# A change to a kernel

A Trainium2 kernel in raw Bass. Each change is traced through the code before it is run; then its result is given, and at the end why.

## The kernel

This version passes the check below. Parts that the changes do not touch are left out, as marked.

~~~python
from contextlib import ExitStack
import concourse.bass as bass
from concourse import mybir
F32 = mybir.dt.float32
F16 = mybir.dt.float16
I32 = mybir.dt.int32
U32 = mybir.dt.uint32
ALU = mybir.AluOpType
ACT = mybir.ActivationFunctionType
AX = mybir.AxisListType
RMAX = bass.bass_isa.ReduceOp.max
P = 128
EPS = 1e-5
EXPONENT_AT = 23
def build(nc, x, src, dst, w1l, w1r, b1, w2l, w2r, b2, router_w, ew1, eb1, ew2, eb2, out):
    N, D = x.shape
    E = src.shape[0]
    KD = D // P
    NT = -(-N // P)
    LAST = N - (NT - 1) * P
    WD = 4
    KEYS = NT * WD
    GW = 8
    HALF = 4
    TILE_GROUPS = P // (GW * WD)
    NW = -(-N // (GW * WD)) * GW
# ... lines 27 to 32 stand in the diff
    NCH = E // CHUNK
    ALL_COLS = 400
    ALL_ROWS = E // ALL_COLS
    AC = NT * P
    NE = router_w.shape[0]
    TOPK = 2
    BATCH = 4
# ... lines 40 to 52 left out
    with ExitStack() as ctx:
        def sb(name, shape, dt):
            return ctx.enter_context(nc.sbuf_tensor(name, shape, dt))
        def sem(name):
            return ctx.enter_context(nc.semaphore(name))
        bank = [ctx.enter_context(nc.psum_tensor(f"bank{i}", [P, 512], F32)) for i in range(4, 8)]
        counts_ps = ctx.enter_context(nc.psum_tensor("counts_ps", [P, 4, 512], F32))
# ... lines 60 to 69 left out
        b1b = sb("b1b", [P, D], F32)
        b2b = sb("b2b", [P, D], F32)
        ident = sb("ident", [P, P], F32)
        ones = sb("ones", [P, P], F32)
        one_h = sb("one_h", [P, 1], F16)
# ... lines 75 to 78 left out
        key_t = sb("key_t", [P, 2 * ALL_COLS], F16)
        lo_t = sb("lo_t", [P, 2 * ALL_COLS], F16)
        rows = sb("rows", [P, 4 * D], F32)
        xt, nrm, nrm_t, zi = (rows[:, k * D:(k + 1) * D] for k in range(4))
        zt = sb("zt", [P, D], F32)
        yo = sb("yo", [P, 2 * D], F16)
        stat = sb("stat", [P, 16], F32)
# ... lines 86 to 89 left out
        flag = sb("flag", [P, 16], F32)
# ... lines 91 to 99 left out
        zero_h = yo[0:ALL_ROWS, 0:P]
        window_at = stat[0:ALL_ROWS, 15:16]
        STEP = 4
        STEPS = ALL_COLS // STEP
        all_src = oh_src[0:ALL_ROWS, :, 0:STEP * P].rearrange("p s (c k) -> p s c k", c=STEP)
        all_key = oh_key[0:ALL_ROWS, :, 0:STEP * KEYS].rearrange("p s (c k) -> p s c k", c=STEP)
        all_iota = iota_4[0:ALL_ROWS, :, 0:1].rearrange("p k a -> p (k a)")
# ... lines 107 to 117 stand in the diff
        dchunk_f = early([CHUNK], F32, NCH)
        dnext = early([2], I32, NCH)
# ... lines 120 to 126 stand in the diff
        row_u = early([NG], U32, WPP)
        crow = early([NG, RUN], I32, WPP)
        cless = early([NG, RUN], F32, WPP)
        start_f = early([NG], F32, WPP)
        start_u = early([NG], U32, WPP)
        cnt_f = early([NG], F32, WPP)
        run_d = early([NG, RUN], I32, WPP)
        run_s = early([NG, RUN], I32, WPP)
        rel = early([NG, RUN], F32, WPP)
        valid = early([NG, RUN], F32, WPP)
        inside = early([NG, RUN], F32, WPP)
        blk_i = early([NG, RUN], I32, WPP)
        lo_i = early([NG, RUN], I32, WPP)
        key_f = early([NG, RUN], F32, WPP)
        key1 = early([NG, RUN], F32, WPP)
        lo1 = early([NG, RUN], F32, WPP)
        last_in = early([NG], F32, WPP)
        not_end = early([NG], F32, WPP)
        deg_eq = early([NT * P // WD, WD], F16, RUN)
# ... lines 146 to 173 left out
        both = later([BATCH, NE], F32)
        pairs_of = later([BATCH, NE], F32)
        before = later([BATCH + 1, NE], F32)
# ... lines 177 to 245 left out
        names = ["edges_in", "x_in", "w_in", "consts", "iota", "first_ge", "firsts", "chunk_ix", "chunk_in", "start_ix",
                 "run_in", "keys", "keys_tr", "keys_in", "onehot", "counted", "adj_in", "wsq", "wnorm", "wsum", "wroot",
                 "scaled", "var_in", "rstd_in", "normed", "nrm_tr", "nrm_t_in", "projected", "hi_in", "yz_in", "z_out",
# ... lines 249 to 260 stand in the diff
        sum_out_of = [sem(f"sum_out{q}") for q in range(RING)]
        yg_in = [sem(f"yg_in{q}") for q in range(RING)]
        ug_in = [sem(f"ug_in{q}") for q in range(RING)]
        block = ctx.enter_context(nc.Block())
        runs_src = src[0:E].rearrange("(p c) -> p c", c=RUN)
        runs_dst = dst[0:E].rearrange("(p c) -> p c", c=RUN)
        chunks = dst.rearrange("(p c) -> p c", c=CHUNK)
        runs_of_dst = dst.rearrange("(p c) -> p c", c=RUN)
        def tile_rows(ap, t):
            return ap[bass.ds(t * P, P), :]
        @block.sync
        def _(sp):
            sp.dma_start(dchunk, chunks).then_inc(S["edges_in"], 16)
            sp.dma_start(dnext[0:NCH - 1, 0:1], chunks[1:NCH, 0:1]).then_inc(S["edges_in"], 16)
            sp.dma_start(xt[:, :], x[0:P, :]).then_inc(S["x_in"], 16)
            for to, (l, r) in ((w, (w1l, w1r)), (w2_early, (w2l, w2r))):
                sp.dma_start(to[:, :, 0:D], l.rearrange("(k p) n -> p k n", p=P)).then_inc(S["w_in"], 16)
                sp.dma_start(to[:, :, D:2 * D], r.rearrange("(k p) n -> p k n", p=P)).then_inc(S["w_in"], 16)
            for b, v in ((b1b, b1), (b2b, b2)):
                sp.dma_start(b[:, :], v.rearrange("(a n) -> a n", a=1).to_broadcast((P, D))).then_inc(S["w_in"], 16)
            sp.wait_ge(S["normed"], 1)
            sp.dma_start(xt[:, :], x[P:2 * P, :]).then_inc(S["x_in"], 16)
# ... lines 283 to 294 stand in the diff
                sp.wait_ge(S["projected"], NT)
                sp.wait_ge(S["adj_in"], NGROUP)
                sp.dma_start(edge_i, dst.rearrange("(p c) -> p c", c=ALL_COLS)).then_inc(S["all_in"], 16)
                sp.wait_ge(S["all_free"], 1)
                sp.dma_start(edge_i, src.rearrange("(p c) -> p c", c=ALL_COLS)).then_inc(S["all_in"], 16)
                sp.wait_ge(S["all_done"], 1)
            sp.wait_ge(S["projected"], NT)
            sp.dma_start(w[:, :, 0:D], w2l.rearrange("(k p) n -> p k n", p=P)).then_inc(S["w_in"], 16)
            sp.dma_start(w[:, :, D:2 * D], w2r.rearrange("(k p) n -> p k n", p=P)).then_inc(S["w_in"], 16)
            sp.wait_ge(S["z_out"], 16 * NT)
            sp.dma_start(zi[:, :], z1_dram[0:P, :]).then_inc(S["z_in"], 16)
            with sp.Fori(0, NT - 1) as t:
                sp.wait_ge(S["h_in"], t + 1)
                sp.dma_start(zi[:, :], tile_rows(z1_dram, t + 1)).then_inc(S["z_in"], 16)
                sp.wait_ge(S["yz_in"], t + 1 + NT)
                sp.dma_start(tile_rows(z2_dram, t), zt[:, :]).then_inc(S["y2_out"], 16)
                sp.dma_start(tile_rows(y2_dram, t), yo[:, :]).then_inc(S["y2_out"], 16)
            sp.wait_ge(S["yz_in"], 2 * NT)
            sp.dma_start(z2_dram[(NT - 1) * P:, :], zt[:, :]).then_inc(S["y2_out"], 16)
            sp.dma_start(y2_dram[(NT - 1) * P:, :], yo[:, :]).then_inc(S["y2_out"], 16)
            sp.wait_ge(S["y2_out"], 32 * NT)
            y2v = y2_dram.rearrange("(t p) c -> p t c", p=P)
            for c in range(NQ):
                sp.dma_start(y[:, NT // NQ * c:NT // NQ * (c + 1), 0:2 * D], y2v[:, NT // NQ * c:NT // NQ * (c + 1), :]
                             ).then_inc(y2_in[c], 16)
                if c == 0:
                    sp.dma_start(zi[:, :], z2_dram[0:P, :]).then_inc(S["z_in"], 16)
                    sp.dma_start(xt[:, :], x[0:P, :]).then_inc(S["x_in"], 16)
# ... lines 323 to 325 left out
            def node_tile(t):
                sp.wait_ge(S["zx_taken"], t + 1)
                sp.dma_start(zi[:, :], tile_rows(z2_dram, t + 1)).then_inc(S["z_in"], 16)
                sp.dma_start(xt[:, :], tile_rows(x, t + 1)).then_inc(S["x_in"], 16)
# ... lines 330 to 333 left out
            with sp.Fori(0, NE) as e:
                node_tile(e + FREE_TILES)
                sp.wait_ge(S["agg"], NT + FREE_TILES)
                for to, w_e in ((ew1_sb, ew1), (ew2_sb, ew2)):
                    sp.dma_start(to[:, bass.ds(e, 1), :].rearrange("p a (k n) -> p (a k) n", n=D),
                                 w_e[bass.ds(e, 1), :, :].rearrange("a (k p) n -> p (a k) n", p=P)
                                 ).then_inc(S["ew_in"], 16)
                for n, b_e in enumerate((eb1, eb2)):
                    sp.dma_start(ew(eb_sb, e, n), b_e[bass.ds(e, 1), :].to_broadcast((P, D))).then_inc(S["ew_in"], 16)
# ... lines 343 to 346 left out
            sp.dma_start(xt[0:LAST, :], x[(NT - 1) * P:N, :]).then_inc(S["x_in"], 16)
# ... lines 348 to 350 left out
            sp.wait_ge(S["table"], 1)
            sp.wait_ge(S["zeros"], 1)
            for e in range(NE):
                end = sp.value_load(end_i[0:1, e:e + 1], min_val=e * REGION, max_val=e * REGION + N)
                sp.dma_start(xs_dram[bass.ds(end, P), :], zero_t[:, 0, :]).then_inc(S["padded"], 16)
            end = sp.value_load(ends_i[0:1, 0:1], min_val=MIN_TILES * P, max_val=YS_TILES * P)
            sp.dma_start(ys_dram[bass.ds(end, SPARE * P), :].rearrange("(t p) n -> p t n", p=P), zero_t
                         ).then_inc(S["padded"], 16)
            sp.wait_ge(S["padded"], 16 * (NE + 1))
# ... lines 360 to 362 left out
            def load_pair(i):
                for h in range(2):
                    row = sp.value_load(tab_ri[0:1, bass.ds(i * 2 + h, 1)], min_val=0, max_val=NE * REGION - P)
                    sp.dma_start(xe[h], xs_dram[bass.ds(row, P), :]).then_inc(xe_in[h], 16)
            load_pair(0)
            sp.wait_ge(S["xe_tr"], 1)
            load_pair(1)
            with sp.Fori(0, pairs) as i:
                sp.wait_ge(S["xe_tr"], i + 2)
# ... lines 372 to 392 left out
        def _(pool):
            g = nc.gpsimd
            g.iota(wstart, [[WD, NW]], base=0, channel_multiplier=0).then_inc(S["iota"], 1)
            g.iota(wlo_i, [[WD * WPP, NG]], base=0, channel_multiplier=WD).then_inc(S["iota"], 1)
            g.iota(iota_4[:, :, :], [[1, P], [0, HALF]], base=1, channel_multiplier=0,
                   allow_small_or_imprecise_dtypes=True).then_inc(S["iota"], 1)
            pool.wait_ge(S["consts"], 1)
# ... lines 400 to 419 stand in the diff
            g.iota(iota_j, [[1, NTAB]], base=0, channel_multiplier=0).then_inc(S["iota"], 1)
            pool.wait_ge(S["tri_in"], 1)
            g.affine_select(out=node[:, NB * BATCH - 1:], in_=node[:, NB * BATCH - 1:], compare_op=ALU.is_ge, fill=0.0,
# ... lines 423 to 425 left out
            def root(t):
                pool.wait_ge(S["var_in"], t + NT + 1)
                g.tensor_tensor(stat[:, 8:9], stat[:, 9:10], stat[:, 10:11], ALU.pow).then_inc(S["rstd_in"], 1)
            def scatter(i, s, rows=P, first=False):
                pool.wait_ge(S["slots"], i * 2 + (s // BATCH + 1))
                pool.sem_inc(S["pool_held"], 1)
# ... lines 432 to 452 left out
            pool.wait_ge(S["table"], 1)
            pool.wait_ge(S["padded"], 16 * (NE + 1))
            pairs = pool.value_load(npair_i[0:1, 0:1], min_val=MIN_PAIRS, max_val=(MAX_TILES + 1) // 2)
            with pool.Fori(0, pairs) as i:
                for h in range(2):
                    pool.wait_ge(S["ye_in"], i * 2 + h + 3)
                    pool.dma_start(ys_dram[bass.ds((i * 2 + h) * P, P), :], ye[h]).then_inc(ye_out[h], 16)
            for h in range(2):
                pool.wait_ge(ye_out[h], pairs * 16)
            def gather(t, s):
                pool.wait_ge(S["gix_in"], t + 1)
                pool.sem_inc(S["pool_held"], 1)
# ... lines 465 to 493 left out
        def group_keep(act, group, slot):
            act.wait_ge(S["counted"], group + 1)
            nc.scalar.activation(
# ... lines 497 to 499 left out
                ACT.Copy).then_inc(S["adj_in"], 1)
        PER3 = 56
        @block.vector
        def _(dve):
# ... lines 504 to 506 left out
            def link(ins):
                count[0] += 1
                ins.then_inc(chain, 1)
                dve.wait_ge(chain, base[0] + count[0])
            v.memset(ident[:, :], 0.0).then_inc(S["consts"], 1)
            v.memset(one_h[:, :], 1.0)
            v.memset(ones[:, :], 1.0).then_inc(S["consts"], 1)
# ... lines 514 to 519 left out
            for j in range(FIRSTS):
                last = v.tensor_scalar(below[:, j, :], wstart, dchunk_f[:, j * RUN:j * RUN + 1], None, ALU.is_gt)
            last.then_inc(S["first_ge"], 1)
            v.tensor_copy(wlo, wlo_i)
            v.tensor_tensor(flag[0:NCH - 1, 1:2], dchunk_f[0:NCH - 1, CHUNK - 1:CHUNK], dnext_f[0:NCH - 1, 0:1],
                            ALU.is_gt)
            link(v.tensor_tensor(falls[:, 0:CHUNK - 1], dchunk_f[:, 0:CHUNK - 1], dchunk_f[:, 1:CHUNK], ALU.is_gt))
            v.tensor_reduce(flag[0:NCH, 0:1], falls[:, 0:CHUNK - 1], AX.X, ALU.max)
# ... lines 528 to 545 stand in the diff
            v.tensor_reduce(scl[:, 3:4], bank[1][:, 0:D], AX.X, ALU.max)
            v.tensor_reduce(scl[:, 4:5], b1sq, AX.X, ALU.add).then_inc(S["wsum"], 1)
            dve.wait_ge(S["wroot"], 1)
            root = scl[:, 8:13]
            link(v.tensor_scalar(scl[:, 5:6], root[:, 1:2], root[:, 2:3], float(D) ** 0.5, ALU.add, ALU.mult))
            link(v.tensor_scalar(scl[:, 5:6], scl[:, 5:6], root[:, 4:5], root[:, 3:4], ALU.add, ALU.mult))
            link(v.tensor_scalar(scl[:, 4:5], root[:, 0:1], float(D) ** 0.5, None, ALU.mult))
            link(v.tensor_scalar(scl[:, 4:6], scl[:, 4:6], 1e-30, None, ALU.max))
            link(v.tensor_scalar(scl_i[:, 0:2], scl[:, 4:6].bitcast(I32), EXPONENT_AT, None, ALU.logical_shift_right))
            link(v.tensor_scalar(scl_i[:, 2:4], scl_i[:, 0:2], -1.0, 268.0, ALU.mult, ALU.add))
# ... lines 556 to 605 stand in the diff
            s1 = scl_i[:, 8:9].bitcast(F32)
# ... lines 607 to 617 stand in the diff
                    if first and q < 2:
# ... lines 619 to 632 stand in the diff
                base[0] = (t - 2) * per
                phase1(t)
                assert count[0] - start == per
            base[0] = 0
            count[0] += per * (NT - 4)
            dve.wait_ge(S["nrm_tr"], NT - 1)
# ... lines 639 to 645 stand in the diff
            dve.wait_ge(S["flag_out"], 1)
            with dve.If(dve.value_load(flag_i[0:1, 0:1], min_val=0, max_val=1) == 1):
                n = [0]
                def then(ins, at=0):
                    n[0] += 1
                    ins.then_inc(S["all_keys"], 1)
                    dve.wait_ge(S["all_keys"], at + n[0])
                dve.wait_ge(S["projected"], NT)
                dve.wait_ge(S["z_out"], 16 * NT)
# ... lines 655 to 664 left out
                with dve.Fori(0, NW) as wi:
                    at, links = wi * 5, n[0]
# ... lines 667 to 674 left out
                    dve.sem_inc(S["held"], 1)
# ... lines 676 to 685 left out
                dve.wait_ge(S["all_degrees"], NT)
            dve.wait_ge(S["deg_counted"], 1)
# ... lines 688 to 690 left out
            def phase2(t, s):
                dve.wait_ge(S["agg"], t + 1)
                dve.wait_ge(S["z_in"], 16 * (t + 1))
                d = rdeg1[:, bass.ds(t, 1)]
                link(v.scalar_tensor_tensor(zi[:, :], counts_ps[:, s, 0:D], d, zi[:, :], ALU.mult, ALU.add))
                dve.wait_ge(S["nrm_tr"], t + NT)
                v.scalar_tensor_tensor(nrm[:, :], counts_ps[:, s, D:2 * D], d, zi[:, :], ALU.mult, ALU.add
                                       ).then_inc(S["h_in"], 1)
            def phase2_split(t, first=False):
                if first:
# ... lines 701 to 707 stand in the diff
            phase2(2, 0)
            phase2_split(1)
            per = 2
# ... lines 711 to 721 left out
            dve.wait_ge(S["projected"], 2 * NT)
# ... lines 723 to 731 left out
            def x2_and_norm(t, s, k, alone=False):
# ... lines 733 to 736 left out
                v.tensor_tensor(zt[:, :], zi[:, :], xt[:, :], ALU.add).then_inc(S["zx_taken"], 1)
# ... lines 738 to 745 left out
                dve.sem_inc(S["held"], 1)
                link(v.bn_aggr(stat[:, 6:8], stat[:, 0:6]))
                v.tensor_scalar(stat[:, 9:10], stat[:, 7:8], EPS, None, ALU.add).then_inc(S["var_in"], 1)
                dve.wait_ge(S["tok_free"], t + 1)
                dve.wait_ge(S["rstd_in"], t + 1 + NT)
                v.tensor_scalar(tok[k], zt[:, :], stat[:, 6:7], stat[:, 8:9], ALU.subtract, ALU.mult
                                ).then_inc(S["normed"], 1)
                dve.wait_ge(S["normed"], t + 1 + NT)
                if not alone:
                    dve.wait_ge(S["u_out"], t * 16)
                v.tensor_tensor(uo, zt[:, :], tok[k], ALU.add).then_inc(S["u_ready"], 1)
            def each(a, n):
                return a.rearrange("p (t a) -> p t a", a=1).to_broadcast((P, a.shape[1], n))
            def choose(j):
# ... lines 760 to 763 left out
                dve.sem_inc(S["held"], 1)
# ... lines 765 to 855 left out
            v.tensor_scalar(npair_i[:, 0:1], npair_i[:, 1:2], 1, None, ALU.logical_shift_right).then_inc(S["table"], 1)
# ... lines 857 to 864 left out
            dve.wait_ge(S["ew_in"], 16 * 4 * NE)
            dve.wait_ge(S["table"], 1)
# ... lines 867 to 870 left out
            def hidden(i, es):
                for h in range(2):
                    dve.wait_ge(S["hid"], i * 2 + h + 1)
                    v.tensor_tensor(hb[h], counts_ps[:, 2 + h, 0:D], ew(eb_sb, es[h], 0), ALU.add
                                    ).then_inc(S["hb_in"], 1)
            def result(i, es, first=False):
                for h in range(2):
# ... lines 878 to 880 left out
                    v.tensor_tensor(ye[h], bank[2 + h][:, 0:D], ew(eb_sb, es[h], 1), ALU.add).then_inc(S["ye_in"], 1)
# ... lines 882 to 888 left out
            def indices(t, s):
                link(v.tensor_copy(gix[:, s, :], slots_y[:, bass.ds(t + AHEAD, 1), :].rearrange("p a k -> p (a k)")))
                v.memset(stat[:, 14:15], 0.0).then_inc(S["gix_in"], 1)
            def combine(t, s, turn, more=True, first=False):
# ... lines 893 to 896 left out
                for k in range(TOPK):
                    ins = v.scalar_tensor_tensor(og[:, s, :], yg[:, s * TOPK + k, :],
# ... lines 899 to 902 left out
                ins.then_inc(S["og_in"], 1)
# ... lines 904 to 920 left out
        @block.tensor
        def _(pe):
            te = nc.tensor
            pe.wait_ge(S["consts"], 2)
# ... lines 925 to 931 stand in the diff
            for q, b in zip(wsq, (bank[3], bank[1])):
# ... lines 933 to 947 stand in the diff
                                 deg_eq[:, t * P // WD:(t + 1) * P // WD, :].rearrange("p w d -> p (w d)"),
                                 one_h[0:RUN, :], start=True, stop=True)
            last.then_inc(S["deg_counted"], 1)
            def transposes(t):
# ... lines 952 to 969 stand in the diff
                else:
                    pe.wait_ge(S["adj_in"], group - 1)
                group_counts(pe, group, slot)
            def phase1(t, first=False, groups=TILE_GROUPS):
                for q in range(groups):
                    counts(t * TILE_GROUPS + q, q % 2, first and q < 2)
                    if q == 1:
                        pe.wait_ge(S["normed"], t + 1)
                        if not first:
# ... lines 979 to 987 stand in the diff
            phase1(NT - 1, groups=NGROUP - (NT - 1) * TILE_GROUPS)
            def aggregate(t, s, mid=None, at=NT // 3, mid2=None, ready=None):
                for b in range(NT):
                    if ready is not None:
                        ready(b)
                    if mid is not None and b == at:
                        mid()
                    if mid2 is not None and b == NT // 4 * 3:
# ... lines 996 to 1010 left out
            with pe.If(pe.value_load(flag_i[0:1, 0:1], min_val=0, max_val=1) == 1):
                pe.wait_ge(S["adj_in"], NGROUP)
                pe.sem_inc(S["all_counted"], 2)
                with pe.Fori(0, NW) as wi:
# ... lines 1015 to 1024 left out
                    te.matmul(counts_ps[:, 0, 0:KEYS], zero_h, all_iota[:, 0:KEYS], start=False, stop=True
                              ).then_inc(S["all_window"], 1)
                pe.wait_ge(S["all_kept"], NW + 1)
                with pe.Fori(0, NT) as t:
                    for b in range(NT):
                        last = te.matmul(bank[2][:, bass.ds(t, 1)], adj[:, b, bass.ds(t * P, P)], one_h[:, :],
                                         start=(b == 0), stop=(b == NT - 1))
                    last.then_inc(S["all_degrees"], 1)
# ... lines 1033 to 1038 stand in the diff
            with pe.Fori(1, NT // 2) as i:
                for q in range(2):
                    phase2(i * 2 + (q + 1), (q + 1) % 2)
            pe.wait_ge(S["h_in"], NT)
            pe.wait_ge(S["nrm_t_in"], 2 * NT - 1)
            transposes(2 * NT - 1)
            project(2 * NT - 1)
            def route(t, k, step, read=None):
                if step == 0:
                    pe.wait_ge(S["normed"], t + 1 + NT)
# ... lines 1049 to 1051 left out
                    last.then_inc(S["nrm_tr"], 1)
                if step == 1:
                    q = (k + AHEAD) % BATCH
                    pe.wait_ge(S["nrm_t_in"], t + 1 + 2 * NT)
                    if q == 0:
                        pe.wait_ge(S["logits_in"], read)
# ... lines 1058 to 1073 left out
            pe.wait_ge(S["rw_in"], 16 * KD)
            pe.wait_ge(S["iota"], 8)
            with pe.Fori(0, (NT - 1) // RING8) as i:
                for r in range(1, RING8 + 1):
                    pe.wait_ge(S["sums_free"], i * RING8 + r)
                    read = i * 2 + (r + 2) // BATCH
# ... lines 1080 to 1087 left out
            def turn_rows(i):
                for h in range(2):
                    pe.wait_ge(xe_in[h], i * 16 + 16)
                    for k in range(KD):
                        last = te.transpose(counts_ps[:, h, k * P:(k + 1) * P], xe[h][:, k * P:(k + 1) * P], ident[:, :])
                last.then_inc(S["xe_tr"], 1)
            pe.wait_ge(S["table"], 1)
            pairs = pe.value_load(npair_i[0:1, 0:1], min_val=MIN_PAIRS, max_val=(MAX_TILES + 1) // 2)
            turn_rows(0)
            pe.wait_ge(S["ew_in"], 16 * 4 * NE)
# ... lines 1098 to 1100 left out
            def hidden(i, es):
                for h in range(2):
                    pe.wait_ge(S["xe_t_in"], i * 2 + h + 1)
# ... lines 1104 to 1106 left out
                    last.then_inc(S["hid"], 1)
            def turn_hidden(i):
                for h in range(2):
                    pe.wait_ge(S["ge_in"], i * 2 + h + 1)
                    for k in range(KD):
                        last = te.transpose(bank[h][:, k * P:(k + 1) * P], ge[h][:, k * P:(k + 1) * P], ident[:, :])
                    last.then_inc(S["ge_tr"], 1)
# ... lines 1114 to 1132 left out
        def _(act):
# ... lines 1134 to 1137 left out
            act.wait_ge(S["deg_counted"], 1)
            def turn(t, func):
                act.wait_ge(S["nrm_tr"], t + 1)
                act.wait_ge(S["projected"], t)
                a.activation(nrm_t[:, :], bank[0][:, 0:D], func).then_inc(S["nrm_t_in"], 1)
            def high(t, to, scale):
                act.wait_ge(S["projected"], t + 1)
                a.activation(to, bank[1][:, 0:D], ACT.Copy, scale=scale).then_inc(S["hi_in"], 1)
# ... lines 1146 to 1151 stand in the diff
                            a.activation(nrm_t[:, :], bank[0][:, 0:D], ACT.Copy).then_inc(S["nrm_t_in"], 1)
# ... lines 1153 to 1158 stand in the diff
            with act.Fori(1, NT - 1) as t:
                phase1(t)
            phase1(NT - 1, groups=NGROUP - (NT - 1) * TILE_GROUPS)
            act.wait_ge(S["flag_out"], 1)
            with act.If(act.value_load(flag_i[0:1, 0:1], min_val=0, max_val=1) == 1):
                act.sem_inc(S["all_kept"], 1)
                with act.Fori(0, NW) as wi:
                    act.wait_ge(S["all_window"], wi + 1)
                    a.activation(adj[:, :, bass.ds(wi * WD, WD)],
                                 counts_ps[:, 0, 0:KEYS].rearrange("p (b d) -> p b d", d=WD), ACT.Copy
                                 ).then_inc(S["all_kept"], 1)
                act.wait_ge(S["all_kept"], NW + 1)
                act.sem_inc(S["all_done"], 1)
# ... lines 1172 to 1179 left out
            def phase3(t):
                act.wait_ge(S["nrm_tr"], t + 1 + 2 * NT)
                a.activation(nrm_t[:, :], bank[0][:, 0:D], ACT.Copy).then_inc(S["nrm_t_in"], 1)
# ... lines 1183 to 1193 left out
            act.wait_ge(S["table"], 1)
            pairs = act.value_load(npair_i[0:1, 0:1], min_val=MIN_PAIRS, max_val=(MAX_TILES + 1) // 2)
            def turn_rows():
                for h in range(2):
                    a.activation(xe_t[h], counts_ps[:, h, 0:D], ACT.Copy).then_inc(S["xe_t_in"], 1)
            a.activation(scl[:, 14:15], scl[:, 8:9], ACT.Gelu)
            def gelu(i):
                for h in range(2):
                    act.wait_ge(S["hb_in"], i * 2 + h + 1)
                    a.activation(ge[h], hb[h], ACT.Gelu).then_inc(S["ge_in"], 1)
            act.wait_ge(S["xe_tr"], 1)
            turn_rows()
            gelu(0)
            act.wait_ge(S["xe_tr"], 2)
            turn_rows()
            with act.Fori(0, pairs) as i:
                for h in range(2):
                    act.wait_ge(S["ge_tr"], i * 2 + h + 1)
                    a.activation(ge_t[h], bank[h][:, 0:D], ACT.Copy).then_inc(S["ge_t_in"], 1)
                gelu(i + 1)
                act.wait_ge(S["xe_tr"], i + 3)
# ... lines 1215 to 1233 left out
~~~

## The check

Each version is built for the chip and then run in the instruction-level simulator with its race detector on. The run must end, and the outputs must be finite and agree with the reference within bounds. A version can fail by a data race, a semaphore race, a deadlock, NaN or inf, wrong values, a read of memory that it has not written, or a refusal by the build. The simulator fills memory that was never written with NaN and refuses most reads of bytes that still belong to an earlier tile. The race detector takes semaphore waits and drains, with what follows from them, as order. Queue order serves between TensorE's matmuls and transposes, except in the row-tile case below; on another engine it does not order a compute instruction's write after an earlier compute instruction's read, whatever the distance. It also counts as data races, when nothing orders them, two engines on one PSUM bank and 32-partition quadrant, reads included; two matmuls from different row tiles of one tiling mode into one bank and quadrant; and two Pool instructions in which different Q7 cores both read or both write the same 16 partitions, the cores being counted from each operand's start partition. A wait on an engine's compute instruction covers its earlier compute instructions. Most reads of SBUF or PSUM bytes last written under another tensor's name are refused, padding included.

## Change 1, to the kernel above

~~~diff
--- before.py
+++ after.py
@@ -27,6 +27,7 @@
     NGROUP = NW // GW
     WPP = 112
     NG = NW // WPP
+    PARTS = ((0, 4), (4, NG))
     RUN = 125
     FIRSTS = 4
     CHUNK = FIRSTS * RUN
@@ -107,11 +108,11 @@
         used = [0]
         adj_flat = adj[:, :, :].rearrange("p b c -> p (b c)")
         def early(shape, dt, parts=P):
-            n = 1
+            n = 1 if dt is F16 else 2
             for d in shape:
                 n *= d
-            a = adj_flat[0:parts, used[0]:used[0] + 2 * n].bitcast(dt)
-            used[0] += 2 * n
+            a = adj_flat[0:parts, used[0]:used[0] + n].bitcast(dt)
+            used[0] += n + n % 2
             assert used[0] <= NT * AC - AC
             return a.rearrange("p (a b) -> p a b", b=shape[1]) if len(shape) == 2 else a
         dchunk = early([CHUNK], I32, NCH)
@@ -120,7 +121,7 @@
         dnext_f = early([2], F32, NCH)
         falls = early([CHUNK], F32, NCH)
         wstart = early([NW], I32, NCH)
-        below = early([FIRSTS, NW], F32, NCH)
+        below = early([FIRSTS, NW], F16, NCH)
         wlo_i = early([NG], I32, WPP)
         wlo = early([NG], F32, WPP)
         row_f = early([NG], F32, WPP)
@@ -249,12 +250,14 @@
                  "agg", "z_in", "h_in", "y2_out", "zx_taken", "sums_free", "logits_in", "tok_free", "node_in", "pad_ok", "flag_in", "flag_all",
                  "tri_in", "rw_in", "u_ready", "u_out", "logits", "top", "expd", "masks", "prefix", "slots",
                  "flag_out", "all_in", "all_free", "all_keys", "all_onehot", "all_counted", "all_open", "all_window", "all_kept",
-                 "all_done", "deg_eq", "deg_counted", "all_degrees", "held", "pool_held", "table", "padded", "zeros", "ew_in", "xe_in", "xe_tr", "xe_t_in", "hid", "hb_in", "ge_in", "ge_tr",
+                 "all_done", "deg_eq", "deg_counted", "all_degrees", "held", "pool_held", "pool_step", "z1_in", "table", "padded", "zeros", "ew_in", "xe_in", "xe_tr", "xe_t_in", "hid", "hb_in", "ge_in", "ge_tr",
                  "ge_t_in", "ye_ps", "ye_in", "ye_out", "gix_in", "yg_in", "ug_in", "og_in", "og_out"]
         S = {n: sem(n) for n in names}
         NQ = 5
         y2_in = [sem(f"y2_in{c}") for c in range(NQ)]
         chain = sem("dve_chain")
+        chunk_in = [sem(f"chunk_in{q}") for q in range(2)]
+        run_in = [sem(f"run_in{q}") for q in range(2)]
         scattered = [sem(f"scattered{q}") for q in range(2)]
         xe_in = [sem(f"xe_in{h}") for h in range(2)]
         ye_out = [sem(f"ye_out{h}") for h in range(2)]
@@ -283,12 +286,12 @@
             with sp.Fori(1, NT - 2) as t:
                 sp.wait_ge(S["normed"], t + 1)
                 sp.dma_start(xt[:, :], tile_rows(x, t + 1)).then_inc(S["x_in"], 16)
-                sp.wait_ge(S["yz_in"], t)
+                sp.wait_ge(S["z1_in"], t)
                 sp.dma_start(tile_rows(z1_dram, t - 1), zt[:, :]).then_inc(S["z_out"], 16)
             sp.wait_ge(S["pad_ok"], 1)
             sp.dma_start(xt[0:LAST, :], x[(NT - 1) * P:N, :]).then_inc(S["x_in"], 16)
             for t in range(NT - 3, NT):
-                sp.wait_ge(S["yz_in"], t + 1)
+                sp.wait_ge(S["z1_in"], t + 1)
                 sp.dma_start(z1_dram[t * P:(t + 1) * P, :], zt[:, :]).then_inc(S["z_out"], 16)
             sp.wait_ge(S["flag_out"], 1)
             with sp.If(sp.value_load(flag_i[0:1, 0:1], min_val=0, max_val=1) == 1):
@@ -400,20 +403,24 @@
             g.affine_select(out=ident[:, :], in_=ident[:, :], compare_op=ALU.not_equal, fill=1.0, base=0,
                             pattern=[[-1, P]], channel_multiplier=1).then_inc(S["iota"], 1)
             pool.wait_ge(S["chunk_ix"], 1)
-            for k in range(NG):
-                g.indirect_dma_start(crow[:, k, :], None, runs_of_dst,
-                                     bass.IndirectOffsetOnAxis(ap=row_u[:, k:k + 1], axis=0)
-                                     ).then_inc(S["chunk_in"], 16)
-            pool.wait_ge(S["start_ix"], 1)
-            for k in range(NG):
-                for r, v in ((run_d, runs_dst), (run_s, runs_src)):
-                    g.indirect_dma_start(r[:, k, :], None, v,
-                                         bass.IndirectOffsetOnAxis(ap=start_u[:, k:k + 1], axis=1)
-                                         ).then_inc(S["run_in"], 16)
+            for part, (lo, hi) in enumerate(PARTS):
+                for k in range(lo, hi):
+                    g.indirect_dma_start(crow[:, k, :], None, runs_of_dst,
+                                         bass.IndirectOffsetOnAxis(ap=row_u[:, k:k + 1], axis=0)
+                                         ).then_inc(chunk_in[part], 16)
+            for part, (lo, hi) in enumerate(PARTS):
+                pool.wait_ge(S["start_ix"], part + 1)
+                for k in range(lo, hi):
+                    for r, v in ((run_d, runs_dst), (run_s, runs_src)):
+                        g.indirect_dma_start(r[:, k, :], None, v,
+                                             bass.IndirectOffsetOnAxis(ap=start_u[:, k:k + 1], axis=1)
+                                             ).then_inc(run_in[part], 16)
             with pool.Fori(0, NT) as t:
                 pool.wait_ge(S["var_in"], t + 1)
-                g.tensor_tensor(stat[:, 8:9], stat[:, 9:10], stat[:, 10:11], ALU.pow).then_inc(S["rstd_in"], 1)
-            pool.wait_ge(S["flag_in"], 1)
+                g.tensor_tensor(stat[:, 8:9], stat[:, 9:10], stat[:, 10:11], ALU.pow).then_inc(S["pool_step"], 1)
+                pool.wait_ge(S["pool_step"], t + 1)
+                g.tensor_tensor(stat[:, 13:14], stat[:, 8:9], stat[:, 12:13], ALU.mult).then_inc(S["rstd_in"], 1)
+            pool.wait_ge(S["flag_in"], len(PARTS))
             g.partition_all_reduce(flag_all[:, :], flag[:, :], P, RMAX).then_inc(S["flag_all"], 1)
             pool.wait_ge(S["agg"], 1)
             g.iota(iota_ei, [[1, NE]], base=0, channel_multiplier=0).then_inc(S["iota"], 1)
@@ -528,18 +535,20 @@
             dve.wait_ge(S["firsts"], 1)
             link(v.tensor_scalar(row_f, bank[2][0:WPP, 0:NG], -1.0, 0.0, ALU.add, ALU.max))
             v.tensor_copy(row_u, row_f).then_inc(S["chunk_ix"], 1)
+            for part, (lo, hi) in enumerate(PARTS):
+                dve.wait_ge(chunk_in[part], 16 * (hi - lo))
+                for k in range(lo, hi):
+                    ins = v.tensor_scalar(cless[:, k, :], crow[:, k, :], wlo[:, k:k + 1], None, ALU.is_lt)
+                link(ins)
+                link(v.tensor_reduce(cnt_f[:, lo:hi], cless[:, lo:hi, :], AX.X, ALU.add))
+                link(v.scalar_tensor_tensor(start_f[:, lo:hi], row_f[:, lo:hi], float(RUN), cnt_f[:, lo:hi],
+                                            ALU.mult, ALU.add))
+                link(v.tensor_scalar(start_f[:, lo:hi], start_f[:, lo:hi], float(E - RUN), None, ALU.min))
+                v.tensor_copy(start_u[:, lo:hi], start_f[:, lo:hi]).then_inc(S["start_ix"], 1)
             dve.wait_ge(S["w_in"], 96)
             v.tensor_tensor(b1sq, b1b[:, :], b1b[:, :], ALU.mult)
             for q, a in zip(wsq, (w[:, :, :], w2_early)):
                 v.tensor_tensor(q, a, a, ALU.mult).then_inc(S["wsq"], 1)
-            dve.wait_ge(S["chunk_in"], 16 * NG)
-            for k in range(NG):
-                ins = v.tensor_scalar(cless[:, k, :], crow[:, k, :], wlo[:, k:k + 1], None, ALU.is_lt)
-            link(ins)
-            link(v.tensor_reduce(cnt_f, cless, AX.X, ALU.add))
-            link(v.scalar_tensor_tensor(start_f, row_f, float(RUN), cnt_f, ALU.mult, ALU.add))
-            link(v.tensor_scalar(start_f, start_f, float(E - RUN), None, ALU.min))
-            v.tensor_copy(start_u, start_f).then_inc(S["start_ix"], 1)
             dve.wait_ge(S["wnorm"], 2)
             v.tensor_reduce(scl[:, 0:1], bank[3][:, 0:D], AX.X, ALU.max)
             v.tensor_reduce(scl[:, 1:3], bank[3][:, :].rearrange("p (s n) -> p s n", s=2), AX.X, ALU.add)
@@ -556,50 +565,47 @@
             link(v.tensor_scalar(scl_i[:, 4:6], scl_i[:, 2:4], -1.0, 254.0, ALU.mult, ALU.add))
             v.tensor_scalar(scl_i[:, 8:10], scl_i[:, 2:4], EXPONENT_AT, None, ALU.logical_shift_left)
             link(v.tensor_scalar(scl_i[:, 10:12], scl_i[:, 4:6], EXPONENT_AT, None, ALU.logical_shift_left))
-            dve.wait_ge(S["run_in"], 32 * NG)
-            for k in range(NG):
-                v.tensor_scalar(rel[:, k, :], run_d[:, k, :], wlo[:, k:k + 1], None, ALU.subtract)
-            v.tensor_scalar(blk_i, run_s, P.bit_length() - 1, None, ALU.logical_shift_right)
-            link(v.tensor_scalar(lo_i, run_s, P - 1, None, ALU.bitwise_and))
-            v.tensor_scalar(inside, rel, 0.0, None, ALU.is_ge)
-            v.tensor_scalar(lo1, lo_i, 1.0, None, ALU.add)
-            link(v.scalar_tensor_tensor(key_f, blk_i, float(WD), rel, ALU.mult, ALU.add))
-            link(v.scalar_tensor_tensor(valid, rel, float(WD), inside, ALU.is_lt, ALU.mult))
-            v.scalar_tensor_tensor(key1, key_f, 1.0, valid, ALU.add, ALU.mult).then_inc(S["keys"], 1)
+            v.memset(deg_eq[:, NW:, :], 0.0)
             link(v.tensor_scalar(not_end, start_f, float(E - RUN), None, ALU.is_lt))
-            v.scalar_tensor_tensor(flag[0:WPP, 2:2 + NG], rel[:, :, RUN - 1:RUN].rearrange("p g a -> p (g a)"), float(WD),
-                                   not_end, ALU.is_lt, ALU.mult).then_inc(S["flag_in"], 1)
-            dve.wait_ge(S["flag_in"], 1)
-            dve.wait_ge(S["keys_tr"], 1)
-            v.memset(deg_eq[:, NW:, :], 0.0)
-            for b in range(2):
+            for part, (lo, hi) in enumerate(PARTS):
+                dve.wait_ge(run_in[part], 32 * (hi - lo))
+                for k in range(lo, hi):
+                    v.tensor_scalar(rel[:, k, :], run_d[:, k, :], wlo[:, k:k + 1], None, ALU.subtract)
+                g_ = slice(lo, hi)
+                v.tensor_scalar(blk_i[:, g_], run_s[:, g_], P.bit_length() - 1, None, ALU.logical_shift_right)
+                link(v.tensor_scalar(lo_i[:, g_], run_s[:, g_], P - 1, None, ALU.bitwise_and))
+                v.tensor_scalar(inside[:, g_], rel[:, g_], 0.0, None, ALU.is_ge)
+                v.tensor_scalar(lo1[:, g_], lo_i[:, g_], 1.0, None, ALU.add)
+                link(v.scalar_tensor_tensor(key_f[:, g_], blk_i[:, g_], float(WD), rel[:, g_], ALU.mult, ALU.add))
+                link(v.scalar_tensor_tensor(valid[:, g_], rel[:, g_], float(WD), inside[:, g_], ALU.is_lt, ALU.mult))
+                v.scalar_tensor_tensor(key1[:, g_], key_f[:, g_], 1.0, valid[:, g_], ALU.add, ALU.mult
+                                       ).then_inc(S["keys"], 1)
+                v.scalar_tensor_tensor(flag[0:WPP, 2 + lo:2 + hi], rel[:, g_, RUN - 1:RUN].rearrange("p g a -> p (g a)"),
+                                       float(WD), not_end[:, g_], ALU.is_lt, ALU.mult).then_inc(S["flag_in"], 1)
+            for part, (lo, hi) in enumerate(PARTS):
+                m, at = (hi - lo) * WPP, lo * WPP
+                dve.wait_ge(S["keys_tr"], part + 1)
+                v.tensor_copy(key_t[0:RUN, at:at + m], counts_ps[0:RUN, part, 0:m])
+                v.tensor_copy(lo_t[0:RUN, at:at + m], counts_ps[0:RUN, 2 + part, 0:m])
                 for d in range(WD):
-                    last = v.tensor_scalar(deg_eq[:, HALF * WPP * b:min(HALF * WPP * (b + 1), NW), d:d + 1]
-                                           .rearrange("p w a -> p (w a)"),
-                                           bank[b][0:RUN, 0:min(HALF, NG - HALF * b) * WPP], float(d), None, ALU.is_equal)
+                    last = v.tensor_scalar(deg_eq[:, at:at + m, d:d + 1].rearrange("p w a -> p (w a)"),
+                                           bank[part][0:RUN, 0:m], float(d), None, ALU.is_equal)
             last.then_inc(S["deg_eq"], 1)
-            for b in range(2):
-                m = min(HALF, NG - HALF * b) * WPP
-                v.tensor_copy(key_t[0:RUN, HALF * WPP * b:HALF * WPP * b + m], counts_ps[0:RUN, b, 0:m])
-                last = v.tensor_copy(lo_t[0:RUN, HALF * WPP * b:HALF * WPP * b + m], counts_ps[0:RUN, 2 + b, 0:m])
-            link(last)
+            dve.wait_ge(S["deg_eq"], 1)
             v.memset(stat[:, 11:12], 0.0).then_inc(S["scaled"], 1)
             def stats(t):
                 dve.wait_ge(S["x_in"], 16 * (t + 1))
                 link(v.bn_stats(stat[:, 0:6], xt[:, :]))
                 dve.sem_inc(S["held"], 1)
                 link(v.bn_aggr(stat[:, 6:8], stat[:, 0:6]))
+                v.tensor_scalar(stat[:, 12:13], stat[:, 6:7], -1.0, None, ALU.mult)
                 v.tensor_scalar(stat[:, 9:10], stat[:, 7:8], EPS, None, ALU.add).then_inc(S["var_in"], 1)
-            def normalise(t, read):
-                dve.wait_ge(S["rstd_in"], t + 1)
-                if read:
-                    dve.wait_ge(S["nrm_tr"], t)
-                v.tensor_scalar(nrm[:, :], xt[:, :], stat[:, 6:7], stat[:, 8:9], ALU.subtract, ALU.mult
-                                ).then_inc(S["normed"], 1)
-            def split_y(t, out_, bias, scale):
+            def split_y(t, out_, scale, bias=None):
                 dve.wait_ge(S["hi_in"], t + 1)
-                v.scalar_tensor_tensor(out_[0], bank[1][:, 0:D], scale, out_[1], ALU.mult, ALU.subtract)
-                v.tensor_tensor(zt[:, :], bank[1][:, D:2 * D], bias, ALU.add).then_inc(S["yz_in"], 1)
+                last = v.scalar_tensor_tensor(out_[0], bank[1][:, 0:D], scale, out_[1], ALU.mult, ALU.subtract)
+                if bias is not None:
+                    last = v.tensor_tensor(zt[:, :], bank[1][:, D:2 * D], bias, ALU.add)
+                last.then_inc(S["yz_in"], 1)
             def yrow(t):
                 return (y[:, bass.ds(t, 1), 0:D].rearrange("p a n -> p (a n)"),
                         y[:, bass.ds(t, 1), D:2 * D].rearrange("p a n -> p (a n)"))
@@ -607,11 +613,7 @@
             s2 = scl_i[:, 9:10].bitcast(F32)
             i1 = scl_i[:, 10:11].bitcast(F32)
             i2 = scl_i[:, 11:12].bitcast(F32)
-            def phase1_split(t, first=False):
-                if not first:
-                    dve.wait_ge(S["z_out"], 16 * t)
-                split_y(t, yrow(t), b1b[:, :], s1)
-            def phase1(t, first=False, groups=TILE_GROUPS, second=False):
+            def phase1(t, first=False, groups=TILE_GROUPS):
                 stats(t)
                 for q in range(groups):
                     group = t * TILE_GROUPS + q
@@ -619,14 +621,12 @@
                         group_onehots_now(group, q % 2)
                     else:
                         group_onehots(dve, group, q % 2)
-                    if q == 0:
-                        normalise(t, not first)
                     if q == 1 and not first:
-                        phase1_split(t - 1, second)
+                        split_y(t - 1, yrow(t - 1), s1)
             phase1(0, True)
             dve.wait_ge(S["deg_counted"], 1)
             v.memset(adj[:, :, NW * WD:AC], 0.0)
-            phase1(1, second=True)
+            phase1(1)
             per = 2
             with dve.Fori(2, NT - 1) as t:
                 start = count[0]
@@ -639,7 +639,7 @@
             link(v.memset(xt[:, :], 0.0))
             v.memset(stat[:, 11:12], 0.0).then_inc(S["pad_ok"], 1)
             phase1(NT - 1, groups=NGROUP - (NT - 1) * TILE_GROUPS)
-            phase1_split(NT - 1)
+            split_y(NT - 1, yrow(NT - 1), s1)
             dve.wait_ge(S["flag_all"], 1)
             link(v.tensor_reduce(flag_all[:, 15:16], flag_all[:, 0:2 + NG], AX.X, ALU.max))
             v.tensor_copy(flag_i[:, 0:1], flag_all[:, 15:16]).then_inc(S["flag_out"], 1)
@@ -701,7 +701,7 @@
                     dve.wait_ge(S["z_out"], 16 * NT)
                 else:
                     dve.wait_ge(S["y2_out"], 32 * t)
-                split_y(t + NT, (yo[:, 0:D], yo[:, D:2 * D]), b2b[:, :], s2)
+                split_y(t + NT, (yo[:, 0:D], yo[:, D:2 * D]), s2, b2b[:, :])
             phase2(0, 0)
             phase2(1, 1)
             phase2_split(0, True)
@@ -925,7 +925,7 @@
             pe.wait_ge(S["first_ge"], 1)
             for k in range(NG):
                 for j in range(FIRSTS):
-                    last = te.matmul(bank[2][0:WPP, k:k + 1], below[:, j, k * WPP:(k + 1) * WPP], ones[0:NCH, 0:1],
+                    last = te.matmul(bank[2][0:WPP, k:k + 1], below[:, j, k * WPP:(k + 1) * WPP], one_h[0:NCH, :],
                                      start=(j == 0), stop=(j == FIRSTS - 1))
             last.then_inc(S["firsts"], 1)
             pe.wait_ge(S["wsq"], 2)
@@ -933,15 +933,15 @@
                 for k in range(KD):
                     last = te.matmul(b[:, :], ones[:, :], q[:, k, :], start=(k == 0), stop=(k == KD - 1))
                 last.then_inc(S["wnorm"], 1)
-            pe.wait_ge(S["keys"], 1)
             pe.wait_ge(S["iota"], 4)
             pe.wait_ge(S["wsum"], 1)
-            for to, a in ((bank, rel), ((counts_ps[:, 0], counts_ps[:, 1]), key1),
-                          ((counts_ps[:, 2], counts_ps[:, 3]), lo1)):
-                for k in range(NG):
-                    last = te.transpose(to[k // HALF][0:RUN, k % HALF * WPP:(k % HALF + 1) * WPP], a[:, k, :],
-                                        ident[0:WPP, 0:WPP])
-            last.then_inc(S["keys_tr"], 1)
+            for part, (lo, hi) in enumerate(PARTS):
+                pe.wait_ge(S["keys"], part + 1)
+                for to, a in ((bank[part], rel), (counts_ps[:, part], key1), (counts_ps[:, 2 + part], lo1)):
+                    for k in range(lo, hi):
+                        last = te.transpose(to[0:RUN, (k - lo) * WPP:(k - lo + 1) * WPP], a[:, k, :],
+                                            ident[0:WPP, 0:WPP])
+                last.then_inc(S["keys_tr"], 1)
             pe.wait_ge(S["deg_eq"], 1)
             for t in range(NT):
                 last = te.matmul(bank[2][:, t:t + 1],
@@ -952,18 +952,22 @@
                 for k in range(KD):
                     last = te.transpose(bank[0][:, k * P:(k + 1) * P], nrm[:, k * P:(k + 1) * P], ident[:, :])
                 last.then_inc(S["nrm_tr"], 1)
-            def project_half(t, k, first=False):
+            def project_half(t, k, first=False, bias=False):
                 if k == 0:
                     pe.wait_ge(S["nrm_t_in"], t + 1)
                     if not first:
                         pe.wait_ge(S["yz_in"], t)
+                        if bias:
+                            pe.wait_ge(S["z1_in"], t)
                 last = te.matmul(bank[1][:, :], nrm_t[:, k * P:(k + 1) * P], w[:, k, :],
-                                 start=(k == 0), stop=(k == KD - 1))
+                                 start=(k == 0), stop=(k == KD - 1 and not bias))
                 if k == KD - 1:
+                    if bias:
+                        last = te.matmul(bank[1][:, D:2 * D], ones[0:1, :], b1b[0:1, :], start=False, stop=True)
                     last.then_inc(S["projected"], 1)
-            def project(t):
+            def project(t, bias=False):
                 for k in range(KD):
-                    project_half(t, k)
+                    project_half(t, k, False, bias)
             def counts(group, slot, fresh):
                 if fresh:
                     pe.wait_ge(S["scaled"], 1)
@@ -979,9 +983,9 @@
                             pe.wait_ge(S["nrm_t_in"], t)
                         transposes(t)
                     if q >= 2:
-                        project_half(t, q - 2, first)
+                        project_half(t, q - 2, first, True)
                 if groups == 2:
-                    project(t)
+                    project(t, True)
             phase1(0, True)
             with pe.Fori(1, NT - 1) as t:
                 phase1(t)
@@ -1033,6 +1037,7 @@
             pe.wait_ge(S["w_in"], 128)
             pe.wait_ge(S["adj_in"], NGROUP)
             pe.wait_ge(S["yz_in"], NT)
+            pe.wait_ge(S["z1_in"], NT)
             phase2(0, 0, True, True)
             phase2(1, 1, True)
             phase2(2, 0)
@@ -1146,6 +1151,12 @@
             def phase1(t, first=False, groups=TILE_GROUPS):
                 for q in range(groups):
                     group_keep(act, t * TILE_GROUPS + q, q % 2)
+                    if q == 0:
+                        act.wait_ge(S["rstd_in"], t + 1)
+                        if not first:
+                            act.wait_ge(S["nrm_tr"], t)
+                        a.activation(nrm[:, :], xt[:, :], ACT.Identity, bias=stat[:, 13:14], scale=stat[:, 8:9]
+                                     ).then_inc(S["normed"], 1)
                     if q == 1:
                         if first:
                             act.wait_ge(S["nrm_tr"], 1)
@@ -1153,6 +1164,10 @@
                         else:
                             turn(t, ACT.Copy)
                     if q == groups - 1:
+                        act.wait_ge(S["projected"], t + 1)
+                        if not first:
+                            act.wait_ge(S["z_out"], 16 * t)
+                        a.activation(zt[:, :], bank[1][:, D:2 * D], ACT.Copy).then_inc(S["z1_in"], 1)
                         high(t, y[:, bass.ds(t, 1), D:2 * D].rearrange("p a n -> p (a n)"),
                              scl_i[:, 8:9].bitcast(F32))
             phase1(0, True)
~~~

### Trace

1. Hunks in order.
- `PARTS = ((0, 4), (4, NG))`.
- `early` counts F16 as one adj column per element, other types as two.
- `below` becomes F16.
- New semaphores: `pool_step`, `z1_in`, lists `chunk_in` and `run_in`.
- sync: z1 stores wait on `z1_in`.
- Pool: gathers in two parts; a second op makes `stat[:, 13:14]`; `flag_in` waits for 2.
- Vector: start indices in parts and moved before `wsq`; keys in parts; `stat[:, 12:13]`; `normalise` removed; phase 1 `split_y` no longer writes `zt`.
- Tensor: `below` against `one_h`; transposes in parts; a bias matmul into `bank[1][:, D:2D]`; a `z1_in` wait.
- Scalar: normalises `xt` into `nrm`, and copies `bank[1][:, D:2D]` into `zt`.

2. Sizes. `2 * D` columns fit a 512-column bank and `KD` halves go at q = 2 and 3, which agrees with D = 256, KD = 2. The last tile has `groups == 2`, so NGROUP = 4(NT-1)+2 = 14·NG, and NT is a multiple of 5: NG = 7, NT = 25, NW = 784. PARTS is 4 and 3 groups. These values are inferred, since N and E are not printed.

3. `early`. `below` is 4·784 = 3136 columns instead of 6272. `used[0] += n + n % 2` keeps every start a multiple of two F16, so each F32 view is 4-byte aligned. `deg_eq` is 800·4 = 3200 columns, matching `[:, NW:, :]`. Both operands of the new firsts matmul are F16. `one_h` is set before the `ones` memset that increments `consts`, and PE waits `consts` for 2. 0/1 counts are exact in fp32 PSUM.

4. Gathers. Pool issues all seven chunk gathers and then waits `start_ix` for 1. Vector waits `chunk_in[0]` for 64 and `chunk_in[1]` for 48; the DMAs are 4·16 and 3·16. `run_in` needs 128 and 96, and there are two DMAs per k. The Trainium skill's DMA page says only the full increment means the data landed; each wait takes its semaphore's full total. `start_u` columns 4:7 are written while columns 0:4 may be read, which is disjoint. A cycle? The chunk gathers need only `chunk_ix`, raised earlier, so none.

5. Vector key loop. `link(lo_i)` covers `rel` and `blk_i`; the link on `valid` covers `inside`, `lo1` and `key_f`; `key1` raises `keys`. `not_end` is linked before the loop. The removed `dve.wait_ge(S["flag_in"], 1)` protected reads of `rel`. Who overwrites those bytes? Scalar's adj writes come after `act.wait_ge(S["deg_counted"], 1)`, Vector's adj memset after the same wait, and `deg_eq` is raised by a later Vector instruction. Pool waits `flag_in` for 2, one per part.

6. Transposes. Part 0 writes `bank[0]` and counts_ps slots 0 and 2; part 1 writes `bank[1]` and slots 1 and 3. Each slot is 512 fp32, one bank. Vector reads part 0's banks after `keys_tr` 1 while PE writes the others: different banks. `bank[1]` was read by Vector before `wsum`, which PE still waits for. Columns run to 448 and 336, as in the old formula. `link(last)` is gone, but `dve.wait_ge(S["deg_eq"], 1)` covers the key copies, and `scaled` follows them for PE.

7. `stat` across tiles. Could Vector overwrite columns 9 or 12 before Pool reads them, now that its `rstd_in` wait is gone? `stats(t+1)` waits `x_in` 16(t+2); sync issues that load after `normed` t+1; Scalar raises it after `rstd_in` t+1; Pool raises that on the multiply reading column 12. The same ring orders Pool's next writes to columns 8 and 13 after Scalar's reads. `pool_step` t+1 orders power before multiply. For tile 24, `xt` is zeroed after `nrm_tr` 24, hence after `normed` 24. In phase 3, `rstd_in` and `normed` begin from 25, as the waits expect.

8. Scalar normalise: SBUF input, `[128,1]` bias and scale operands; ScalarE computes func(scale·in + bias), giving x·rstd − mean·rstd. The `xt` load is ordered through Vector and Pool. `nrm` is reused after `nrm_tr` t. Identity is in the activation sets.

9. `zt`. For tile t Scalar waits `projected` t+1 and, after the first tile, `z_out` 16t. Tile 0 writes freely. Tile 1: sync's trip t = 1 waits `normed` 2, loads x, waits `z1_in` 1, stores tile 0. A middle trip is alike, since `normed` t+1 comes at q = 0, before the copy. At the end: sync's last trip, t = 22, stores tile 21 and then waits `pad_ok`. Scalar's copy of tile 23 needs tile 22 stored. Can Vector reach `pad_ok`? `counts(95)` needs `adj_in` 94, met at Scalar's q = 1, before its wait. `nrm_tr` 24 also comes at q = 1, and `split_y(22)` needs `hi_in` 23, finished earlier. So `pad_ok` is raised and sync stores tile 22. Tile 24 waits for tile 23's store likewise. Phase 2 Vector writes `zt` after `z_out` 16·NT.

10. `bank[1]` between engines. Scalar makes the z copy, then `high`, which raises `hi_in`; Vector's read waits `hi_in` t+1, which covers both. PE's next project waits `yz_in` t and `z1_in` t. Phase 2's first project follows `z1_in` 25. No unordered pair remains.

11. Bias matmul: `ones[0:1, :]` and `b1b[0:1, :]`, both F32, K = 1, M = 128. The first `start=True` matmul covers all 512 columns and 128 partitions, so the written bits are set and the bias adds once, to the z half only. `b1b` is loaded before `w_in` 96, reached through `wsq`. Does K = 1 make a second row tile in the bank? It starts at row 0, inside the 128-row matmul's rows and in another tiling mode. The rule names different row tiles of one tiling mode, so it does not match. The matmul with `stop=True` writes only the second half; the Trainium skill's PSUM page says the last flag has no observable effect on hardware.

12. Link count: `stats` still links twice, so `per = 2` holds; `split_y` adds none. Whether columns 12 and 13 of `stat` have another use in left-out lines cannot be seen.

13. Forecast: no fault was found. The riskiest new access is Scalar's `zt` write, closed by `act.wait_ge(S["z_out"], 16 * t)`; next is the K = 1 accumulation into `bank[1]`. A pass is expected.

Verdict before the run: it passes the check (chance of passing: 84 in 100).

### Result

The version passed the check.

## Why change 1 passed

A near version failed with a data race:

~~~text
PsumBankConflict: PSUM bank conflict (core 0): DVE READ(bank5) and the earlier Activation READ(bank5) both use PSUM bank 1, partitions 0-31, and nothing orders them: the earlier instruction is Activation instruction #9 and engine DVE is only synchronized with Activation instructions through #8.
Prior Instruction I-5687 : ACT Activation out=[dt.float32@zt_set:[[256, 128], [1, 256]]] in=[dt.float32@bank5_set+256:[[512, 128], [1, 256]], 0, 1, 0] func=ActivationFunctionType.Copy  update:S[z1_in]++1
[cut]
~~~

From that version to this one:

~~~diff
--- before.py
+++ after.py
@@ -1165,9 +1165,10 @@
                             turn(t, ACT.Copy)
                     if q == groups - 1:
-                        high(t, y[:, bass.ds(t, 1), D:2 * D].rearrange("p a n -> p (a n)"),
-                             scl_i[:, 8:9].bitcast(F32))
+                        act.wait_ge(S["projected"], t + 1)
                         if not first:
                             act.wait_ge(S["z_out"], 16 * t)
                         a.activation(zt[:, :], bank[1][:, D:2 * D], ACT.Copy).then_inc(S["z1_in"], 1)
+                        high(t, y[:, bass.ds(t, 1), D:2 * D].rearrange("p a n -> p (a n)"),
+                             scl_i[:, 8:9].bitcast(F32))
             phase1(0, True)
             with act.Fori(1, NT - 1) as t:
~~~

The easiest place to break is `bank[1]` at the end of each tile in phase 1. Scalar reads its columns `D:2 * D` into `zt`, and `high` reads columns `0:D`. Vector's `split_y` then reads columns `0:D` after `dve.wait_ge(S["hi_in"], t + 1)`.

By the check's rule, two engines on one bank and 32-partition quadrant conflict, reads included, so disjoint columns do not help. Here the `zt` copy stands before `high`. Since a wait on an engine's compute instruction covers its earlier compute instructions, the increment of `hi_in` in `high` covers both reads.

In the near version `high` came first. Vector, released by `hi_in`, could read the bank while Scalar's copy was still running. The message names that copy (out `zt_set`, in `bank5_set+256`, update `S[z1_in]++1`); `bank5` is `bank[1]`. It says Vector is synchronized with Scalar only through #8 while the copy is #9. Instruction #8 is likely `high`.

PE's next writes to the bank are held by the waits on `yz_in` and `z1_in`. The Trainium skill's PSUM page reports read-with-read collisions on trn2 too. The near version on a chip: not run.

The trace in hindsight. The forecast was right. Step 10 decided it: "then `high`, which raises `hi_in`; Vector's read waits `hi_in` t+1, which covers both" is the very order that the near version lacked.

Recounted: 98 groups and 25 tiles; `chunk_in` totals 64 and 48; `run_in` totals 128 and 96; sync's last loop trip is t = 22, and `counts(95)` waits `adj_in` 94.

Step 13 put Scalar's `zt` write first and did not list the reads of `bank[1]` as the riskiest, though step 10 had closed them. Step 2's sizes were inferred, and step 12 left other uses of `stat` columns 12 and 13 unseen. The pass settles the `stat` columns for the checker, along with step 11's doubt over the K = 1 matmul; it does not print the sizes, which stay inferred. The chip is not run.

To carry over. When a change adds a second read of a PSUM bank on one engine, check that the waits or drains releasing another engine onto that bank and 32-partition quadrant cover the last of those reads, as a wait on its increment or on that of a later compute instruction of that engine does, directly or through another engine's waits, even where the columns are disjoint and both accesses only read.
